# A change to a kernel

A Trainium2 kernel in Tile for eight cores. Each change is traced through the code before it is run; then its result is given, and at the end why.

## The inputs

From the reference program:

~~~python
kernel_name = 'mk_cond_resid_d1_seqx_r2_6301cc'
_drawn_inputs = setup_float32
def setup_float32(seed: int=0):
    np.random.seed(seed)
    _w = jnp.asarray
    def _rec_inputs():
        import jax
        import jax.numpy as jnp
        _rk = jax.random.key(0)
        x = -0.0002928 + 1 * jax.random.normal(jax.random.fold_in(_rk, 1), (8, 512, 512), jnp.float32)
        _lenS = 512 - jax.random.randint(jax.random.fold_in(_rk, 7), (8,), 0, max(1, 512 // 4) + 1, jnp.int32)
        _lenS2 = 512 - jax.random.randint(jax.random.fold_in(_rk, 8), (8,), 0, max(1, 512 // 4) + 1, jnp.int32)
        cond_1024 = 0.0061147 + 1.02565 * jax.random.normal(jax.random.fold_in(_rk, 11), (8, 512), jnp.float32)
        return (x, cond_1024)
    x, cond_1024 = _rec_inputs()
    def _L0_cond_setup():
        import jax, jax.numpy as jnp
        import numpy as np
        D_MODEL = 512
        NUM_HEADS = 16
        HEAD_DIM = D_MODEL // NUM_HEADS
        def _split_heads(t):
            B, S, _ = t.shape
            return t.reshape(B, S, NUM_HEADS, HEAD_DIM).transpose(0, 2, 1, 3)
        key = jax.random.key(0)
        ks = jax.random.split(key, 8)
        B, S = (4, 512)
        scale = 1.0 / np.sqrt(D_MODEL)
        return {'x': jax.random.normal(ks[0], (B, S, D_MODEL), jnp.float32), 'tokens': jax.random.normal(ks[1], (B, 1, D_MODEL), jnp.float32), 'Wq': jax.random.normal(ks[2], (D_MODEL, D_MODEL), jnp.float32) * scale, 'bq': jnp.zeros((D_MODEL,), jnp.float32), 'Wk': jax.random.normal(ks[3], (D_MODEL, D_MODEL), jnp.float32) * scale, 'bk': jnp.zeros((D_MODEL,), jnp.float32), 'Wv': jax.random.normal(ks[4], (D_MODEL, D_MODEL), jnp.float32) * scale, 'bv': jnp.zeros((D_MODEL,), jnp.float32)}
    _L0_cond_all = _L0_cond_setup()
    _L0_cond_in = {k: v for k, v in _L0_cond_all.items() if k in ('Wq', 'bq', 'Wk', 'bk', 'Wv', 'bv')}
    del _L0_cond_all
    return {'x': x, 'cond_1024': cond_1024, 'L0_cond_Wq': _L0_cond_in['Wq'], 'L0_cond_bq': _L0_cond_in['bq'], 'L0_cond_Wk': _L0_cond_in['Wk'], 'L0_cond_bk': _L0_cond_in['bk'], 'L0_cond_Wv': _L0_cond_in['Wv'], 'L0_cond_bv': _L0_cond_in['bv']}
def setup_float32(seed=0):
    import zlib
    import numpy as np
    out = dict(_drawn_inputs(seed))
    spreads = {'L0_cond_bq': (0.0, 0.38), 'L0_cond_bk': (0.0, 0.8), 'L0_cond_bv': (0.0, 0.1)}
    factors = {}
    for name, (base, spread) in spreads.items():
        noise = np.random.default_rng([zlib.crc32(name.encode()), seed]).standard_normal(out[name].shape)
        drawn = base * np.exp(spread * noise) if base else spread * noise
        out[name] = jnp.asarray(drawn.astype(out[name].dtype))
    for name, factor in factors.items():
        out[name] = (out[name] * factor).astype(out[name].dtype)
    return out
def setup_inputs():
    return {k: jnp.asarray(v).astype(jnp.bfloat16) for k, v in setup_float32(0).items()}
~~~

## The kernel

This version passes the check below.

~~~python
import math
import concourse.bass as bass
from concourse import mybir
from concourse.libnrt import (
    PhysicalAddress,
    get_dma_mask_from_physical,
    logical_to_physical_core_id,
)
from concourse.masks import make_identity
BF = mybir.dt.bfloat16
F32 = mybir.dt.float32
ACT = mybir.ActivationFunctionType
ALU = mybir.AluOpType
ENG = mybir.EngineType
R = 8
S = 512
D = 512
H = 16
HD = 32
P = 128
NT = S // P
NG = 4
ARMS = 128
HP = P // 2
HS = S // 2
XW = S + 16
NREC = (NG * NT + 2) * 4
SUM_MIN, SUM_MAX = 1e-30, 1e30
C2 = 2 * P
def input_shard_spec():
    return {}
def _peer(arm, rank):
    lg = arm.logical - arm.logical % 8 + rank
    phys = logical_to_physical_core_id(lg, node_id_4=arm.node_id_4, trn_type="TRN2")
    return PhysicalAddress.from_phys(phys, node_id=arm.node_id_4)
def _mask(arm, src, dst):
    return get_dma_mask_from_physical(_peer(arm, src).phys, _peer(arm, dst).phys)
def kernel(tc, ins, outs):
    nc = tc.nc
    x, cond = ins["x"], ins["cond_1024"]
    wq, wk, wv = ins["L0_cond_Wq"], ins["L0_cond_Wk"], ins["L0_cond_Wv"]
    bq, bv = ins["L0_cond_bq"], ins["L0_cond_bv"]
    ov = outs[0][:, :, :].rearrange("r (t p) d -> p t r d", p=P)
    scale = 1.0 / math.sqrt(HD)
    with (
        tc.sbuf_pool(name="const", bufs=1) as const,
        tc.sbuf_pool(name="work", bufs=3) as work,
        tc.sbuf_pool(name="probs", bufs=1) as probs,
        tc.psum_pool(name="ps_s", bufs=3) as ps_s,
        tc.psum_pool(name="ps_m", bufs=2) as ps_m,
    ):
        recv_a = [const.tile([P, R, 2, C2], BF, name=f"recv_a{k}") for k in range(2)]
        recv_b = [const.tile([P if k < NT - 1 else HP, R, C2], BF, name=f"recv_b{k}") for k in range(NT + 1)]
        xT = const.tile([P, NT, XW], BF, name="xT")
        w0T = [const.tile([P, NT, P], BF, name=f"w0T{k}") for k in range(2)]
        wqT = const.tile([P, NT, D - P], BF, name="wqT")
        wkT = const.tile([P, NT, D - P], BF, name="wkT")
        wvT = const.tile([P, NT, D], BF, name="wvT")
        w0 = const.tile([P, 2, D], BF, name="w0")
        xs = const.tile([P, NT, D], BF, name="xs")
        bvb = const.tile([P, D], BF, name="bvb")
        xb = const.tile([P, NT, D], F32, name="xb")
        xs2 = const.tile([HP, C2], BF, name="xs2")
        xb2 = const.tile([HP, C2], F32, name="xb2")
        bqT = const.tile([P, NT], BF, name="bqT")
        vsb = [const.tile([P, NT, H // 2, HD + 1], BF, name=f"vsb{c}") for c in range(2)]
        ident = const.tile([P, P], BF, name="ident")
        junk = const.tile([P, HS], BF, name="junk")
        dummy = const.tile([P, 1], F32, name="dummy")
        nc.vector.memset(junk[:], 0.0)
        recs = const.tile([P, NREC], F32, name="recs")
        in_range = const.tile([P, NREC], F32, name="in_range")
        flags = const.tile([P, R], F32, name="flags")
        xn = const.tile([P, NT, D], BF, name="xn")
        q_all = const.tile([P, NG, S], BF, name="q_all")
        k_all = const.tile([P, NG, S], BF, name="k_all")
        v_all = const.tile([P, NT, H, HD + 1], BF, name="v_all")
        ones = const.tile([P, 1], F32, name="ones")
        unsafe = const.tile([1, 1], mybir.dt.int32, name="unsafe")
        def piece_a(q):
            return recv_a[q // 2][:, 0, q % 2]
        nc.vector.memset(dummy[:], 0.0)
        with tc.manual_schedule(engines={ENG.SP, ENG.Pool, ENG.Activation}):
            nc.sync.dma_start(w0[:, 1], wk[0:P, :])
            nc.scalar.dma_start(w0[:, 0], wq[0:P, :])
            make_identity(nc, ident[:])
            for arm in tc.SwitchCoreId([ENG.SP, ENG.Pool], n=ARMS):
                me = arm.logical % R
                nc.sync.dma_start_transpose(xT[:, :, HS:S], x[me, 0:HS])
                nc.sync.dma_start_transpose(xT[:, :, 0:HS], x[me, HS:])
                nc.gpsimd.dma_start(
                    xT[:, :, S], cond[me].rearrange("(t p) -> p t", p=P), allow_slow_non_contiguous=True
                )
            nc.scalar.activation(dummy[:], dummy[:], ACT.Exp)
            nc.scalar.dma_start(bqT[:], bq[:].rearrange("(t p) -> p t", p=P), allow_slow_non_contiguous=True)
            nc.sync.dma_start_transpose(wkT[:], wk[P:D, :])
            nc.sync.dma_start_transpose(wqT[:], wq[P:D, :])
            nc.sync.dma_start_transpose(wvT[:], wv[:, :])
            for arm in tc.SwitchCoreId([ENG.SP], n=ARMS):
                me = arm.logical % R
                for t in range(NT):
                    nc.sync.dma_start(xs[:, t], x[me, t * P : (t + 1) * P])
                nc.sync.dma_start(xs2[:], x[me, S - HP :, C2:])
            nc.sync.dma_start(bvb[:], bv[:].partition_broadcast(P))
        nc.vector.memset(recs[HP:, NREC - 16 :], 1.0)
        nc.vector.memset(flags[:], float(NREC))
        nc.vector.memset(ones[:], 1.0)
        for c in range(2):
            nc.vector.memset(vsb[c][:, :, :, HD : HD + 1], 1.0)
        for t in range(NT):
            nc.gpsimd.tensor_tensor(xb[:, t], xs[:, t], bvb[:], op=ALU.add)
        nc.gpsimd.tensor_tensor(xb2[:], xs2[:], bvb[0:HP, C2:], op=ALU.add)
        qT = [const.tile([P, S], BF, name=f"qT{g}") for g in range(NG)]
        kT = [const.tile([P, S], BF, name=f"kT{g}") for g in range(NG)]
        weighed = []
        where = {}
        def w_cols(n, g):
            if g == 0:
                return w0T[n]
            return (wqT, wkT)[n][:, :, (g - 1) * P : g * P]
        def proj(n, g, half):
            w = w_cols(n, g)
            c0, c1 = (0, HS) if half else (HS, S + (n == 0 and g > 0))
            ps = ps_m.tile([P, HS + 1], F32, name="ps", tag="m")
            for kt in range(NT):
                nc.tensor.matmul(ps[:, 0 : c1 - c0], w[:, kt], xT[:, kt, c0:c1], start=kt == 0, stop=kt == NT - 1)
            ts = slice(half * HS, (half + 1) * HS)
            if n == 0:
                bias = qb[:, g : g + 1] if half else ps[:, HS : HS + 1]
                nc.vector.tensor_scalar(
                    qT[g][:, ts],
                    ps[:, 0:HS],
                    bias,
                    None if half else bq2[:, g : g + 1],
                    op0=ALU.add,
                    op1=ALU.bypass if half else ALU.add,
                )
                if not half:
                    nc.vector.tensor_tensor(qb[:, g : g + 1], bias, bq2[:, g : g + 1], op=ALU.add)
            else:
                nc.vector.tensor_copy(kT[g][:, ts], ps[:, 0:HS])
        def first_bias():
            ps = ps_s.tile([P, 1], F32, name="ps", tag="s")
            for c in range(NT):
                nc.tensor.matmul(ps[:], w0T[0][:, c], xT[:, c, S : S + 1], start=c == 0, stop=c == NT - 1)
            nc.vector.tensor_tensor(qb[:, 0:1], ps[:], bq2[:, 0:1], op=ALU.add)
        def first_q(q):
            ps = ps_m.tile([P, P], F32, name="ps", tag="m")
            ts = slice(q * P, (q + 1) * P)
            for c in range(NT):
                nc.tensor.matmul(
                    ps[:], w0T[0][:, c], xT[:, c, HS + ts.start : HS + ts.stop], start=c == 0, stop=c == NT - 1
                )
            if q:
                nc.vector.tensor_scalar(qT[0][:, ts], ps[:], qb[:, 0:1], None, op0=ALU.add)
            else:
                nc.scalar.activation(qT[0][:, ts], ps[:], ACT.Identity, bias=qb[:, 0:1])
        def first_k(kt):
            ps = (ps_s if kt else ps_m).tile([P, P], F32, name="ps", tag="s" if kt else "m")
            for c in range(NT):
                nc.tensor.matmul(
                    ps[:], w0T[1][:, c], xT[:, c, HS + kt * P : HS + (kt + 1) * P], start=c == 0, stop=c == NT - 1
                )
            nc.scalar.copy(kT[0][:, kt * P : (kt + 1) * P], ps[:])
        def first_scores(q, *kts):
            n = len(kts) * P
            sc = [ps_s.tile([P, 2, S], F32, name="s") for _ in range(2)]
            pt = [probs.tile([P, 2, n], BF, name=f"first{q}{kts[0]}_{j}") for j in range(2)]
            for j in range(2):
                for m, kt in enumerate(kts):
                    for b in range(2):
                        r = slice((2 * j + b) * HD, (2 * j + b + 1) * HD)
                        nc.tensor.matmul(
                            sc[j][:, b, m * P : (m + 1) * P],
                            kT[0][r, kt * P : (kt + 1) * P],
                            qT[0][r, q * P : (q + 1) * P],
                            start=True,
                            stop=True,
                            skip_group_check=True,
                        )
                        where[2 * j + b, kt, q, None] = (pt[j], b, m * P)
                nc.scalar.activation(pt[j][:], sc[j][:, :, 0:n], ACT.Exp, scale=scale)
                yield
        def proj_k(g):
            ps = ps_m.tile([P, 2, HS], F32, name="ps", tag="m")
            for kt in range(NT):
                nc.tensor.matmul(
                    ps[:].rearrange("p b c -> p (b c)"),
                    w_cols(1, g)[:, kt],
                    xT[:, kt, 0:S],
                    start=kt == 0,
                    stop=kt == NT - 1,
                )
            for half in range(2):
                nc.vector.tensor_copy(kT[g][:, half * HS : (half + 1) * HS], ps[:, 1 - half])
        def proj_v(c, *tt):
            pv = ps_m.tile([P, len(tt), C2], F32, name="pv", tag="m")
            for u, t in enumerate(tt):
                c0 = (t * P + HS) % S
                for kt in range(NT):
                    nc.tensor.matmul(
                        pv[:, u],
                        xT[:, kt, c0 : c0 + P],
                        wvT[:, kt, c * C2 : (c + 1) * C2],
                        start=kt == 0,
                        stop=kt == NT - 1,
                        skip_group_check=True,
                    )
            nc.vector.tensor_copy(
                vsb[c][:, tt[0] : tt[0] + len(tt), :, 0:HD], pv[:].rearrange("p t (h d) -> p t h d", d=HD)
            )
        lo2, hi2, all4 = (0, 1), (2, 3), (0, 1, 2, 3)
        blocks = [((0,), kts, qts, None) for kts in (lo2, hi2) for qts in (lo2, hi2)]
        for g, qts in ((1, lo2), (1, hi2), (2, lo2), (3, lo2)):
            blocks += [((g,), lo2, qts, None), ((g,), hi2, qts, None)]
        blocks += [((g,), all4, (2,), None) for g in (2, 3)]
        blocks += [((2, 3), all4, (3,), k) for k in (0, 1)]
        def scores(w):
            gs, kts, qts, k = blocks[w]
            lo = qts[0] * P + (k or 0) * HP
            n = len(qts) * P if k is None else HP
            sc = [ps_s.tile([P, 2, S], F32, name="s") for _ in range(2)]
            pt = [probs.tile([P, 2, S], BF, name=f"pt{w}_{j}") for j in range(2)]
            for hs in [range(4)] if w > 1 else [range(2), range(2, 4)]:
                for m, (g, kt) in enumerate((g, kt) for g in gs for kt in kts):
                    for hh in hs:
                        r = slice(hh * HD, (hh + 1) * HD)
                        nc.tensor.matmul(
                            sc[hh // 2][:, hh % 2, m * n : (m + 1) * n],
                            kT[g][r, kt * P : (kt + 1) * P],
                            qT[g][r, lo : lo + n],
                            start=True,
                            stop=True,
                            skip_group_check=True,
                        )
                        for j, q in enumerate(qts):
                            where[4 * g + hh, kt, q, k] = (pt[hh // 2], hh % 2, m * n + j * P)
            for j in range(2):
                last = (w, j) == (len(blocks) - 1, 1)
                for cs in (slice(0, S), slice(S, S + HS), slice(S + HS, 2 * S)) if last else [slice(0, 2 * S)]:
                    dst, src = (a[:].rearrange("p b c -> p (b c)")[:, cs] for a in (pt[j], sc[j]))
                    nc.scalar.activation(dst, src, ACT.Exp, scale=scale)
        def steps(*units, k=None, heads=(0, 1, 2, 3)):
            n = P if k is None else HP
            nh, h0 = len(heads), heads[0]
            if k and (h0 == 0 or units == (15,)):
                end = ps_s.tile([P, 2, S], F32, name="end", tag="s")
                acc = end[0:n, 0, 0 : len(units) * nh * (HD + 1)].rearrange("p (u h d) -> p u h d", h=nh, d=HD + 1)
            else:
                acc = ps_m.tile([n, len(units), nh, HD + 1], F32, name="acc", tag="m")
            for u, i in enumerate(units):
                for hh in heads:
                    for kt in range(NT):
                        pt, b, col = where[i // NT * 4 + hh, kt, i % NT, k]
                        nc.tensor.matmul(
                            acc[:, u, hh - h0],
                            pt[:, b, col : col + n],
                            vsb[i // NT // 2][:, kt, 4 * (i // NT % 2) + hh],
                            start=kt == 0,
                            stop=kt == NT - 1,
                            skip_group_check=True,
                        )
            yield
            c0 = sum(weighed)
            weighed.append(len(units) * nh)
            rec = recs[0:n, c0 : c0 + weighed[-1]].rearrange("p (u h o) -> p u h o", h=nh, o=1)
            nc.vector.reciprocal(rec, acc[:, :, :, HD : HD + 1])
            yield
            if k is not None:
                row, res = recv_b[NT - 1 + k][:, 0], xb2[:] if k else xb[0:HP, NT - 1, C2:]
            if h0 == 3:
                for u, i in enumerate(units):
                    cs = slice((i // NT - 2) * P + h0 * HD, (i // NT - 2) * P + (h0 + 1) * HD)
                    nc.vector.scalar_tensor_tensor(
                        row[:, cs], acc[:, u, 0, 0:HD], rec[:, u, 0], res[:, cs], op0=ALU.mult, op1=ALU.add
                    )
                return
            tmp = work.tile([n, len(units), nh, HD], F32, name="tmp")
            nc.vector.tensor_tensor(
                tmp[:], acc[:, :, :, 0:HD], rec.broadcast_to([n, len(units), nh, HD]), op=ALU.mult
            )
            yield
            if k is not None:
                dst, res = (
                    a.rearrange("p (u c) -> p u c", c=P)[:, :, h0 * HD : (h0 + nh) * HD]
                    for a in (row, res)
                )
                add = nc.gpsimd if k or h0 else nc.vector
                add.tensor_tensor(dst, tmp[:].rearrange("p u h d -> p u (h d)"), res, op=ALU.add)
                return
            for u, i in enumerate(units):
                g, q = divmod(i, NT)
                cs = slice((g % 2) * P, (g % 2 + 1) * P)
                dst = piece_a(q) if g < 2 else recv_b[q][:, 0]
                add = nc.vector if g == 3 else nc.gpsimd
                add.tensor_tensor(
                    dst[:, cs], tmp[:, u].rearrange("p h d -> p (h d)"), xb[:, q, g * P : (g + 1) * P], op=ALU.add
                )
        def weigh(*units):
            for _ in steps(*units):
                pass
        qb = const.tile([P, NG], F32, name="qb")
        bq2 = const.tile([P, NG], F32, name="bq2")
        with tc.collective(replica_groups=[list(range(R))], shared_outs=[t[:] for t in recv_a + recv_b + [flags]], sems=9) as cc:
            done = cc.sems[7]
            def exchange(*pieces):
                for arm in tc.SwitchCoreId([ENG.Pool, ENG.SP], n=ARMS):
                    me = arm.logical % R
                    if me == 0 and pieces[0][0] == 0:
                        cc.wait_entry_barrier(synchronizes=[t[:] for t in recv_a + recv_b + [flags]])
                    for slot, buf, stores in pieces:
                        if me:
                            to = _peer(arm, 0)
                            cc.remote_dma(
                                buf(me),
                                buf(0),
                                remote_sem=cc.sems[slot],
                                local_sem=done,
                                pid=to.pnc,
                                routing_id=to.rid,
                                dma_engine_mask=_mask(arm, me, 0),
                            )
                        else:
                            n = sum(bin(_mask(arm, r, 0)).count("1") for r in range(1, R))
                            cc.wait_inc(cc.sems[slot], n, acquire=[src for _, src in stores])
                            for dst, src in stores:
                                if dst is None:
                                    continue
                                nc.sync.dma_start(dst, src)
            def send_a(k):
                exchange(
                    (
                        k,
                        lambda r: recv_a[k][:, r].rearrange("p t c -> p (t c)"),
                        [(ov[:, 2 * k + t, :, 0:C2], recv_a[k][:, :, t]) for t in range(2)],
                    )
                )
            def send_b(q):
                exchange((2 + q, lambda r: recv_b[q][:, r], [(ov[:, q, :, C2:D], recv_b[q][:])]))
            def send_b3(j):
                b = recv_b[NT - 1 + j]
                n = HP // (1 + j)
                parts = [slice(r, r + n) for r in range(0, HP, n)]
                exchange(
                    (
                        NT + 1 + j,
                        lambda r: b[:, r],
                        [(ov[j * HP + rs.start : j * HP + rs.stop, NT - 1, :, C2:D], b[rs]) for rs in parts],
                    )
                )
            with tc.manual_schedule(engines={ENG.PE, ENG.Activation, ENG.DVE}):
                def spin(n):
                    warm = ps_m.tile([P, HS], F32, name="warm", tag="m")
                    for j in range(4 * n):
                        cs = slice(j % 4 * HP, (j % 4 + 1) * HP)
                        nc.tensor.matmul(warm[:, cs], junk[:, 0:P], junk[:, cs], start=True, stop=True)
                def go(*parts):
                    for part in parts:
                        next(part, None)
                f0, f1, f2 = first_scores(0, 0), first_scores(0, 1), first_scores(1, 0, 1)
                spin(10)
                for n in (1, 0):
                    tp = ps_s.tile([P, NT, P], BF, name="tp", tag="s")
                    for kt in range(NT):
                        nc.tensor.transpose(tp[:, kt], w0[:, n, kt * P : (kt + 1) * P], ident[:])
                    nc.vector.tensor_copy(w0T[n][:], tp[:])
                nc.vector.tensor_scalar(bq2[:], bqT[:], 2.0, None, op0=ALU.mult)
                spin(2)
                first_k(0)
                first_bias()
                first_q(0)
                first_k(1)
                first_q(1)
                go(f0, f0, f1)
                proj(0, 0, 1)
                go(f1, f2, f2)
                plan = [
                    [(proj, 1, 0, 1), (proj, 0, 1, 0)],
                    [(proj, 1, 1, 0), (proj, 0, 1, 1)],
                    [(proj, 1, 1, 1), (proj_v, 0, 0, 1)],
                    [(proj_v, 0, 2), (proj_v, 0, 3)],
                    [(proj_k, 2), (proj, 0, 2, 0)],
                    [(weigh, 0, 1), (proj, 0, 2, 1)],
                    [(weigh, 4, 5), (send_a, 0), (proj, 1, 3, 0)],
                    [(weigh, 2, 3), (proj, 0, 3, 0)],
                    [(weigh, 6, 7), (send_a, 1), (proj, 1, 3, 1)],
                    [(proj_v, 1, 0), (proj_v, 1, 1)],
                    [(proj_v, 1, 2, 3), (proj, 0, 3, 1)],
                    [(weigh, 8, 12), (send_b, 0), (spin, 3)],
                    [(weigh, 9, 13), (send_b, 1), (spin, 3)],
                    [(weigh, 10, 14), (send_b, 2), (spin, 3)],
                    [],
                ]
                for w, fill in enumerate(plan):
                    scores(w + 1)
                    for f, *a in fill:
                        f(*a)
                p0, p1 = (steps(11, 15, k=0, heads=hs) for hs in (lo2, hi2))
                p2, p3 = (steps(11, 15, k=1, heads=hs) for hs in (lo2, (2,)))
                p4, p5 = (steps(i, k=1, heads=(3,)) for i in (11, 15))
                go(p0, p1, p0, p0, p1, p0, p1, p1)
                send_b3(0)
                go(p2, p3, p4, p5, p2, p2, p3, p4, p5, p2, p3, p3, p4, p5)
                send_b3(1)
            nc.vector.tensor_scalar(in_range[:], recs[:], 1.0 / SUM_MAX, 1.0 / SUM_MIN, op0=ALU.max, op1=ALU.min)
            nc.vector.scalar_tensor_tensor(
                in_range[:], in_range[:], 1.0, recs[:], op0=ALU.mult, op1=ALU.is_equal, accum_out=flags[:, 0:1]
            )
            exchange((8, lambda r: flags[:, r : r + 1], [(None, flags[:])]))
            for arm in tc.SwitchCoreId([ENG.Pool], n=ARMS):
                me = arm.logical % R
                if me:
                    cc.wait_inc(
                        done,
                        8 * bin(_mask(arm, me, 0)).count("1"),
                        acquire_for_writing=[t[:, 0] for t in recv_a + recv_b],
                        block_collective=True,
                    )
        total = ps_m.tile([1, R], F32, name="total", tag="m")
        nc.tensor.matmul(total[:], ones[:], flags[:], start=True, stop=True)
        count = work.tile([1, 1], F32, name="count")
        nc.vector.tensor_reduce(count[:], total[:], axis=mybir.AxisListType.X, op=ALU.add)
        nc.vector.tensor_scalar(unsafe[:], count[:], float(R * P * NREC), None, op0=ALU.not_equal)
        redo = nc.values_load(unsafe[0:1, 0:1], min_val=0, max_val=1)
        with tc.If(redo > 0):
            nc.gpsimd.memset(v_all[:, :, :, HD : HD + 1], 1.0)
            with tc.For_i(0, R, 1) as b:
                nc.gpsimd.dma_start(xn[:], x[bass.ds(b, 1)].rearrange("o (t p) d -> p (o t) d", p=P))
                nc.gpsimd.dma_start(
                    xT[:, :, S : S + 1],
                    cond[bass.ds(b, 1)].rearrange("o (t p) -> p t o", p=P),
                    allow_slow_non_contiguous=True,
                )
                with tc.For_i(0, NT, 1) as t:
                    ts = bass.ds(t * P, P)
                    xt = ps_m.tile([P, NT, P], BF, name="xt", tag="m")
                    for kt in range(NT):
                        nc.tensor.transpose(xt[:, kt], xn[:, bass.ds(t, 1), kt * P : (kt + 1) * P], ident[:])
                    nc.vector.tensor_copy(xT[:, :, ts], xt[:])
                    va = ps_m.tile([P, D], F32, name="va", tag="m")
                    for kt in range(NT):
                        nc.tensor.matmul(va[:], xT[:, kt, ts], wvT[:, kt], start=kt == 0, stop=kt == NT - 1)
                    nc.vector.tensor_copy(
                        v_all[:, bass.ds(t, 1), :, 0:HD], va[:].rearrange("p (o h d) -> p o h d", o=1, d=HD)
                    )
                def slow_proj(weights, gs):
                    pb = ps_m.tile([P, 1], F32, name="pb", tag="m")
                    for kt in range(NT):
                        nc.tensor.matmul(
                            pb[:], weights(0, kt), xT[:, kt, S : S + 1], start=kt == 0, stop=kt == NT - 1
                        )
                    nc.vector.tensor_tensor(qb[:, 0:1], bq2[:, gs], pb[:], op=ALU.add)
                    for n in range(2):
                        ps = ps_m.tile([P, S], F32, name="ps", tag="m")
                        for kt in range(NT):
                            nc.tensor.matmul(
                                ps[:], weights(n, kt), xT[:, kt, 0:S], start=kt == 0, stop=kt == NT - 1
                            )
                        dst = (q_all, k_all)[n][:, gs].rearrange("p o c -> p (o c)")
                        if n == 0:
                            nc.vector.tensor_scalar(dst, ps[:], qb[:, 0:1], None, op0=ALU.add)
                        else:
                            nc.vector.tensor_copy(dst, ps[:])
                slow_proj(lambda n, kt: w0T[n][:, kt], slice(0, 1))
                with tc.For_i(0, NG - 1, 1) as j:
                    slow_proj(lambda n, kt: (wqT, wkT)[n][:, kt, bass.ds(j * P, P)], bass.ds(j + 1, 1))
                with tc.For_i(0, NT, 1) as q, tc.For_i(0, NG, 1) as g:
                    row = work.tile([P, P], BF, name="row")
                    res = work.tile([P, P], F32, name="res")
                    gs, g1, q1 = bass.ds(g * P, P), bass.ds(g, 1), bass.ds(q, 1)
                    nc.vector.tensor_tensor(res[:], xn[:, q1, gs], bvb[:, gs], op=ALU.add)
                    for hh in range(4):
                        r = slice(hh * HD, (hh + 1) * HD)
                        sc = ps_s.tile([P, S], F32, name="sc", tag="s")
                        qh = work.tile([HD, P], BF, name="qh")
                        kh = work.tile([HD, S], BF, name="kh")
                        nc.vector.tensor_copy(qh[:], q_all[r, g1, bass.ds(q * P, P)].rearrange("p o c -> p (o c)"))
                        nc.gpsimd.tensor_copy(kh[:], k_all[r, g1, :].rearrange("p o c -> p (o c)"))
                        nc.tensor.matmul(sc[:], qh[:], kh[:], start=True, stop=True)
                        peak = work.tile([P, 1], F32, name="peak")
                        nc.vector.tensor_reduce(peak[:], sc[:], axis=mybir.AxisListType.X, op=ALU.max)
                        nc.vector.tensor_scalar(peak[:], peak[:], -scale, None, op0=ALU.mult)
                        pr = work.tile([P, S], BF, name="pr")
                        nc.scalar.activation(pr[:], sc[:], ACT.Exp, bias=peak[:], scale=scale)
                        prt = ps_m.tile([P, NT, P], BF, name="prt", tag="m")
                        for kt in range(NT):
                            nc.tensor.transpose(prt[:, kt], pr[:, kt * P : (kt + 1) * P], ident[:])
                        prs = work.tile([P, NT, P], BF, name="prs")
                        nc.vector.tensor_copy(prs[:], prt[:])
                        av = ps_m.tile([P, HD + 1], F32, name="av", tag="m")
                        for kt in range(NT):
                            nc.tensor.matmul(
                                av[:], prs[:, kt], v_all[:, kt, bass.ds(g * 4 + hh, 1)], start=kt == 0, stop=kt == NT - 1
                            )
                        inv = work.tile([P, 1], F32, name="inv")
                        nc.vector.reciprocal(inv[:], av[:, HD : HD + 1])
                        nc.vector.scalar_tensor_tensor(
                            row[:, r], av[:, 0:HD], inv[:], res[:, r], op0=ALU.mult, op1=ALU.add
                        )
                    nc.gpsimd.dma_start(
                        outs[0][bass.ds(b, 1), bass.ds(q * P, P), gs].rearrange("o p d -> p (o d)"), row[:]
                    )
~~~

## The check

Each version is built for the chip and then run in the instruction-level simulator with its race detector on. The run must end, and the outputs must be finite and agree with the reference within bounds. A version can fail by a data race, a semaphore race, a deadlock, NaN or inf, wrong values, a read of memory that it has not written, or a refusal by the build. The simulator fills memory that was never written with NaN and refuses most reads of bytes that still belong to an earlier tile. Tile gives a tile its slot at its first write; tiles of one tag take their slots in the order in which the code first writes them, while other ready work may be reordered; a deadlock over slots is found when the kernel is built.

## Change 1, to the kernel above

~~~diff
--- before.py
+++ after.py
@@ -98,8 +98,8 @@
             nc.sync.dma_start_transpose(wvT[:], wv[:, :])
             for arm in tc.SwitchCoreId([ENG.SP], n=ARMS):
                 me = arm.logical % R
-                for t in range(NT):
-                    nc.sync.dma_start(xs[:, t], x[me, t * P : (t + 1) * P])
+                for t in range(0, NT, 2):
+                    nc.sync.dma_start(xs[:, t : t + 2], x[me, t * P : (t + 2) * P].rearrange("(t p) d -> p t d", p=P))
                 nc.sync.dma_start(xs2[:], x[me, S - HP :, C2:])
             nc.sync.dma_start(bvb[:], bv[:].partition_broadcast(P))
         nc.vector.memset(recs[HP:, NREC - 16 :], 1.0)
@@ -302,14 +302,21 @@
         qb = const.tile([P, NG], F32, name="qb")
         bq2 = const.tile([P, NG], F32, name="bq2")
         with tc.collective(replica_groups=[list(range(R))], shared_outs=[t[:] for t in recv_a + recv_b + [flags]], sems=9) as cc:
-            done = cc.sems[7]
-            def exchange(*pieces):
-                for arm in tc.SwitchCoreId([ENG.Pool, ENG.SP], n=ARMS):
+            done = cc.sems[8]
+            everyone = range(R)
+            def exchange(buf, *parts, engines=(ENG.SP,)):
+                for arm in tc.SwitchCoreId([ENG.Pool, *engines], n=ARMS):
                     me = arm.logical % R
-                    if me == 0 and pieces[0][0] == 0:
+                    if me == 0 and parts[0][0] == 0:
                         cc.wait_entry_barrier(synchronizes=[t[:] for t in recv_a + recv_b + [flags]])
-                    for slot, buf, stores in pieces:
-                        if me:
+                    for slot, ranks, stores in parts:
+                        if me == 0:
+                            n = sum(bin(_mask(arm, r, 0)).count("1") for r in ranks if r)
+                            first = max(ranks[0], 1)
+                            cc.wait_inc(cc.sems[slot], n, acquire=[buf(slice(first, ranks[-1] + 1))])
+                            for eng, dst, src in stores:
+                                eng.dma_start(dst, src)
+                        elif me in ranks:
                             to = _peer(arm, 0)
                             cc.remote_dma(
                                 buf(me),
@@ -320,33 +327,33 @@
                                 routing_id=to.rid,
                                 dma_engine_mask=_mask(arm, me, 0),
                             )
-                        else:
-                            n = sum(bin(_mask(arm, r, 0)).count("1") for r in range(1, R))
-                            cc.wait_inc(cc.sems[slot], n, acquire=[src for _, src in stores])
-                            for dst, src in stores:
-                                if dst is None:
-                                    continue
-                                nc.sync.dma_start(dst, src)
             def send_a(k):
                 exchange(
-                    (
-                        k,
-                        lambda r: recv_a[k][:, r].rearrange("p t c -> p (t c)"),
-                        [(ov[:, 2 * k + t, :, 0:C2], recv_a[k][:, :, t]) for t in range(2)],
-                    )
+                    lambda r: recv_a[k][:, r].rearrange("p t c -> p (t c)" if isinstance(r, int) else "p r t c -> p r (t c)"),
+                    (k, everyone, [(nc.sync, ov[:, 2 * k + t, :, 0:C2], recv_a[k][:, :, t]) for t in range(2)]),
                 )
             def send_b(q):
-                exchange((2 + q, lambda r: recv_b[q][:, r], [(ov[:, q, :, C2:D], recv_b[q][:])]))
+                exchange(
+                    lambda r: recv_b[q][:, r],
+                    (2 + q, everyone, [(nc.sync, ov[:, q, :, C2:D], recv_b[q][:])]),
+                )
             def send_b3(j):
                 b = recv_b[NT - 1 + j]
-                n = HP // (1 + j)
-                parts = [slice(r, r + n) for r in range(0, HP, n)]
+                def stores(eng, ranks, *cuts):
+                    rs = slice(ranks[0], ranks[-1] + 1)
+                    return [
+                        (eng, ov[j * HP + lo : j * HP + hi, NT - 1, rs, C2:D], b[lo:hi, rs])
+                        for lo, hi in zip((0, *cuts), (*cuts, HP))
+                    ]
+                if j == 0:
+                    exchange(lambda r: b[:, r], (5, everyone, stores(nc.sync, everyone, HP // 2)))
+                    return
+                near, far = everyone[: R // 2], everyone[R // 2 :]
                 exchange(
-                    (
-                        NT + 1 + j,
-                        lambda r: b[:, r],
-                        [(ov[j * HP + rs.start : j * HP + rs.stop, NT - 1, :, C2:D], b[rs]) for rs in parts],
-                    )
+                    lambda r: b[:, r],
+                    (6, near, stores(nc.scalar, near)),
+                    (7, far, stores(nc.sync, far, HP // 2)),
+                    engines=(ENG.SP, ENG.Activation),
                 )
             with tc.manual_schedule(engines={ENG.PE, ENG.Activation, ENG.DVE}):
                 def spin(n):
@@ -406,7 +413,7 @@
             nc.vector.scalar_tensor_tensor(
                 in_range[:], in_range[:], 1.0, recs[:], op0=ALU.mult, op1=ALU.is_equal, accum_out=flags[:, 0:1]
             )
-            exchange((8, lambda r: flags[:, r : r + 1], [(None, flags[:])]))
+            exchange(lambda r: flags[:, r : r + 1] if isinstance(r, int) else flags[:, r], (8, everyone, []))
             for arm in tc.SwitchCoreId([ENG.Pool], n=ARMS):
                 me = arm.logical % R
                 if me:
~~~

### Trace

1. Hunks in order.
 - Load hunk: the `xs` load goes from four DMAs to two, each `xs[:, t : t + 2]`, on SP.
 - Exchange hunk: `done` moves from `cc.sems[7]` to `cc.sems[8]`. `exchange` takes one `buf`, parts `(slot, ranks, stores)` and an engine list. The wait sums the mask bits over `ranks` and acquires `buf(slice(first, ranks[-1] + 1))`.
 - Old wait branch: removed along with its acquire of every store source.
 - `send_a`, `send_b`: same slots 0, 1 and 2 to 4, with new acquire views.
 - `send_b3`: slot 5 for j = 0. For j = 1, slot 6 (ranks 0 to 3, store on Activation) and slot 7 (ranks 4 to 7, stores on SP).
 - Flags: slot 8, no stores, acquire of `flags[:, 1:8]`.

2. The load. At t = 0, `x[me, 0:256].rearrange("(t p) d -> p t d", p=P)` is [128, 2, 512] with row t*128 + p at [p, t]. The target `xs[:, 0:2]` is [128, 2, 512]. At t = 2 the rows are 256 to 511 and the target is `xs[:, 2:4]`. All four blocks are filled and each partition receives the row it had before. The SBUF side steps partitions only in dim 0, as the Trainium skill's DMA page demands. No cast is made, since both sides are bfloat16. The reader `nc.gpsimd.tensor_tensor(xb[:, t], xs[:, t], bvb[:], op=ALU.add)` names the same bytes, so Tile orders it after the DMA that covers them.

3. Shapes of `buf`. In `send_a(0)` a sender has int r, so `recv_a[0][:, r]` is [128, 2, 256] and becomes [128, 512]. Rank 0 passes slice(1, 8), giving [128, 7, 2, 256], which `"p r t c -> p r (t c)"` turns into [128, 7, 512]. The call `buf(0)` is an int too. In `send_b(1)`, `recv_b[1][:, 1:8]` is [128, 7, 256]. For flags, int r gives `flags[:, r : r + 1]` and the slice gives [128, 7]. `me` is `arm.logical % R`, and it already serves as a plain index in `x[me, ...]`. The lambdas are called inside `exchange` before `k` or `q` can change.

4. Does each wait count match its increments? Slots 0 to 5 use `everyone`: rank 0 sums masks over r = 1..7 because of `for r in ranks if r`, and each of ranks 1 to 7 sends once under `elif me in ranks`. Slot 6: `near` is range(0, 4), the sum runs over 1, 2, 3, and those ranks send on `cc.sems[6]`. Slot 7: `far` is range(4, 8), the sum runs over 4..7, and `first = max(4, 1)` is 4. Rank 2 sends only the near part, rank 6 only the far part. Neither set can feed the other's semaphore.

5. Is the total on `done` still 8 per sender? Rank 2 sends a0, a1, b0, b1, b2, b3(0), near and flags, which is eight. Rank 6 has far in place of near, again eight. All use `_mask(arm, me, 0)`, so `8 * bin(_mask(arm, me, 0)).count("1")` is exact.

6. Suspicion: `done` and the flags slot are both `cc.sems[8]`. Can a wait be met by the wrong increments? On rank 0, `me == 0` never reaches `remote_dma`, so no send of its own increments its semaphore 8 locally. Of the DMAs, only the remote side of the seven flags DMAs raises it, since `remote_sem=cc.sems[slot]` equals 8 for that part alone. Rank 0's wait asks for exactly those. On ranks 1 to 7 every remote DMA goes to `_peer(arm, 0)`, so no remote increment arrives there, and semaphore 8 counts only their own eight sends. Rank 0 skips the later wait through `if me:`. The big picture page of the Trainium skill puts 256 semaphores in each NeuronCore, so index 8 on two cores is two counters. How the builder keeps its own count of `wait_inc` across arms is not printed. The earlier `done` waits already stand in separate arms with separate expectations. Index 8 is inside `sems=9`.

7. The narrowed acquires. Rows 1 to 7 are acquired, yet the stores read row 0 as well, for example `recv_a[k][:, :, t]` with t a partition-axis-free index over all r. Who orders row 0? It is written locally by `add.tensor_tensor(dst[:, cs], ...)`, or for the last pieces by `add.tensor_tensor(dst, ...)` and `scalar_tensor_tensor` into `row`, and these are plain Tile writes issued in code ahead of the switch. The DMA that reads them gets its dependency from access history. For j = 1, the near store covers `b[0:64, 0:4]`: row 0 by Tile, rows 1 to 3 by the slot 6 acquire. The far stores read rows 4 to 7 only, all acquired by slot 7. While the near store reads, far senders write rows 4 to 7, which are different bytes.

8. The output slices. `stores(nc.sync, everyone, 32)` zips (0, 32) with (32, 64), so `ov[0:32, 3, 0:8, 256:512]` and `ov[32:64, ...]` pair with `b[0:32, 0:8]` and `b[32:64, 0:8]`, shapes [32, 8, 256]. Near with no cuts zips (0,) with (64,): `ov[64:128, 3, 0:4, 256:512]` is [64, 4, 256] and matches `b[0:64, 0:4]`. Far gives two [32, 4, 256] pieces in rows 64 to 95 and 96 to 127. Every output element of t = 3 is stored once, so nothing is missing and no two stores overlap.

9. Activation in a switch, inside a manual schedule that lists it. Can it block anything the switch needs? `send_b3(1)` follows the last `go(...)`, and all exps of the fast path were emitted before it, the last of them by `scores` in the plan loop. Activation reaches the switch after its last exp, and the DVE and Pool work feeding row 0 needs only exps already in front. Rank 0's Activation then waits for the slot 6 arrival, which depends on other ranks that wait on nothing from rank 0 beyond the entry barrier. That barrier is still reached through `parts[0][0] == 0` in `send_a(0)`. Nothing later in the fast path needs Activation. A DMA from ACT is HWDGE, which the DMA page of the Trainium skill permits, and the code already starts loads there. It is an ordinary copy, no transpose.

10. Flags and the redo. Column 0 is written by `accum_out=flags[:, 0:1]`, and columns 1 to 7 on rank 0 are acquired. The memset of `flags` stands ahead of the collective, which lists `flags` in `shared_outs`, and precedes remote arrival. The matmul `total` therefore reads ordered data, column 0 by Tile and the others by the acquire. The redo's stores to `outs[0]` overlap the new ACT store's region, and Tile tracks that DRAM tensor as it does for SP.

11. Weighing. No count, shape or ordering fault was found. The riskiest new access is the near store's read of row 0 outside its acquire, closed by the local Tile writes into `recv_b[NT - 1 + k][:, 0]`. The remaining doubt is semaphore 8 in two roles, which the `me == 0` and `if me:` branches keep on separate cores, with builder bookkeeping unseen. The forecast is that the version should pass.

Verdict before the run: it passes the check (chance of passing: 77 in 100).

### Result

The version failed with a semaphore race.

~~~text
concourse.bass_interp.WorkerRaceCondition: Worker process crashed during simulation: 2 (exit code 1), 3 (exit code 1), 4 (exit code 1)
Worker 2 raised bass_rust.SemaphoreRace: PE (I-12423) waits for semaphore $109 collective_8_88 >= 80, which can be met by Pool (I-1344) (incremented it to 16), Pool (I-1637) (incremented it to 32), Pool (I-1919) (incremented it to 48), Pool (I-2137) (incremented it to 64), Pool (I-2371) (incremented it to 80) and also by Pool (I-1637) (incremented it to 32), Pool (I-1919) (incremented it to 48), Pool (I-2137) (incremented it to 64), Pool (I-2371) (incremented it to 80), Pool (I-2612) (incremented it to 96): on hardware the wait may pass after either.
(The other workers' errors are in this exception's `raised`, and on stderr.)
~~~

## Trying a fix

Step 6 named the fault, semaphore 8 in two roles, but cleared it wrongly. The join pads ranks 1 to 7 to rank 0's announced flags count, likely the 80 of `collective_8_88 >= 80`. PE's wait, likely `total` reading `flags`, is met by Pool's send completions, 16 to 80 or 32 to 96.

~~~diff
--- before.py
+++ after.py
@@ -302,6 +302,6 @@
         qb = const.tile([P, NG], F32, name="qb")
         bq2 = const.tile([P, NG], F32, name="bq2")
-        with tc.collective(replica_groups=[list(range(R))], shared_outs=[t[:] for t in recv_a + recv_b + [flags]], sems=9) as cc:
-            done = cc.sems[8]
+        with tc.collective(replica_groups=[list(range(R))], shared_outs=[t[:] for t in recv_a + recv_b + [flags]], sems=10) as cc:
+            done = cc.sems[9]
             everyone = range(R)
             def exchange(buf, *parts, engines=(ENG.SP,)):
~~~

Arrivals keep slots 0 to 8, and send completions get `cc.sems[9]` alone. On a sender, semaphore 8 is then raised by no send, so nothing but the join's padding meets the `total` wait. Semaphore 9 still collects eight sends. The collective needs one semaphore more, and whether the builder's pool has room for it is not printed. A fault in the split store on Activation could also have been hidden. Both seem less likely than a pass. Chance of passing: 88 in 100.

The patched version passed the check.

The run confirms that separating the two roles removes the reported race and that the collective accepts ten semaphores; the patched version was not run on a chip. It cures the fault: on ranks 1 to 7 no send raises the semaphore of the flags count any more. It gives up one semaphore and no part of the change. Moving the flags part to the new slot instead, with `done` left at `cc.sems[8]`, would separate them too.

## Why change 1 failed

The rule that decides, settled from the tools: where the arms announce different totals, a dependent after the join waits for the largest, on every core, and increments that are ordered neither after that wait nor after those it counted race with it where they can meet the count in place of those. Before the change, `done` had `cc.sems[7]`, a slot that no part used, so no send completion could meet the flags count.

On a chip only the checker objects: rank 2 receives no remote flags, its column 0 is ordered locally, and an early pass of that wait would change no data (not run).

The trace in hindsight. Step 6 asked the right question and closed it wrongly. It held that "Rank 0's wait asks for exactly those" and that on ranks 1 to 7 semaphore 8 "counts only their own eight sends". What these say of the DMA increments is true; the error lies in who waits. It took for granted that only rank 0 waits on the flags count, because the call stands under `if me == 0:`. That call only declares a count, and the reader of `flags` is the matmul for `total`, outside every switch. Following the readers of `flags` past the join would have shown the wait on the senders as well.

Step 10 repeats the slip by treating the matmul's ordering only for rank 0's columns. Step 11 then ranked the near store's row 0 as the riskiest access and kept semaphore 8 as a leftover doubt, "on separate cores". The patched version leaves that store as it was and passes.

The count of eight sends in step 5 holds, and so do the load, shape and store checks in steps 2, 3 and 8.

To carry over. When a change lets a collective's local completion counter share a semaphore with a receive slot announced in one arm, look for later reads and writes of the acquired buffer after the join: every core that makes one waits there, and on the senders their own unordered sends can meet the count.
